# A change to a kernel

A Trainium2 kernel in raw Bass. Each change is traced through the code before it is run; then its result is given, and at the end why.

## The kernel

This version passes the check below.

~~~python
from contextlib import ExitStack
import concourse.bass as bass
from concourse import mybir
P = 128
QUAD = 32
WHOLE = 10
PE_TAKES = {"whole": 1.4, "group": 0.45, "fill": 1.1, "tiles": 0.33, "layer1": 2.6, "layer2": 1.75, "layer3": 0.45}
HANDS_TAKE = {"whole": 2.3, "group": 0.5, "fill": 0.35, "tiles": 0.55, "layer1": 0.6, "layer2": 0.4, "layer3": 0.3}
PACKING = 2.3
HAND_OVER = 0.25
GATHER, FIRST_LANDING = 1.038, 4.9
FIRST_TABLE, PREPARED = 7.75, 13.6
def plan_steps(ahead, n_whole, groups, n_chunks, n_fills):
    streams = [
        [("group", n) for n in range(len(groups))],
        [("fill", (c, f)) for c in range(n_chunks) for f in range(n_fills)],
        [(step, c) for c in range(n_chunks) for step in ("tiles", "layer1", "layer2", "layer3")],
        [("whole", (k, h)) for k in range(n_whole) for h in range(2)],
    ]
    gathers = [sum(end - first for _, first, end in groups[:n + 1]) for n in range(len(groups))]
    never = float("inf")
    now, hands = 0.0, PREPARED
    done = {}
    prepared = {(k, h): FIRST_TABLE + (PREPARED - FIRST_TABLE) * k / (ahead - 1) for k in range(ahead) for h in range(2)}
    plan, banks, half_done = [], [], False
    def ready(step, x):
        if step == "group":
            return never if half_done else FIRST_LANDING + GATHER * gathers[x]
        if step == "whole":
            return prepared[x]
        bank_free = done[banks[-2]] if step in ("fill", "tiles") and len(banks) > 1 else 0.0
        if step == "fill":
            needed = [("group", n) for n, (c, _, _) in enumerate(groups) if c == x[0]]
            if x[0] > 0:
                needed.append(("whole", (n_whole - 1, 1)))
        elif step == "tiles":
            needed = [("fill", (x, n_fills - 1))] + [("layer1", x - 1)] * (x > 0)
        else:
            needed = [({"layer1": "tiles", "layer2": "layer1", "layer3": "layer2"}[step], x)]
        return max([bank_free] + [done.get(s, never) for s in needed])
    while any(streams):
        best = min((stream for stream in streams if stream), key=lambda stream: max(now, ready(*stream[0])))
        step, x = best.pop(0)
        now = max(now, ready(step, x)) + PE_TAKES[step]
        if step == "whole":
            half_done = x[1] == 0
            done[step, x] = now + HAND_OVER + HANDS_TAKE["group"]
            if x[0] + ahead < n_whole:
                hands += HANDS_TAKE[step]
                prepared[x[0] + ahead, x[1]] = hands + HAND_OVER
        else:
            free = now if step == "group" else max(now, hands)
            done[step, x] = free + HANDS_TAKE[step] + 2 * HAND_OVER
            if step != "group":
                hands = free + HANDS_TAKE[step] + HAND_OVER
            if step == "fill" and x[1] == n_fills - 1:
                hands += PACKING
                done["fill", x] += PACKING
        if step in ("fill", "tiles"):
            banks.append((step, x))
        plan.append((step, x, round(now, 1)))
    return [(step, x) for step, x, _ in plan], plan
def slot_order(row_counts):
    small = sorted(range(len(row_counts)), key=lambda f: (row_counts[f], f))[:WHOLE]
    return sorted(small) + [f for f in range(len(row_counts)) if f not in small]
def pair_places(n_slots, at):
    places = []
    for j in range(1, n_slots, 2):
        places.append((j, at, j + 1))
        at += 2 * (j + 1)
    return places, at
def dlrm_tower_kernel(nc, dense, ids, ids_whole, tables, w1, b1, w2, b2, w3, out):
    F32, F32R, I32 = mybir.dt.float32, mybir.dt.float32r, mybir.dt.int32
    ALU, ACT = mybir.AluOpType, mybir.ActivationFunctionType
    NF = len(tables)
    NG = NF - WHOLE
    B, NDENSE = dense.shape
    H1, H2 = w2.shape
    CHUNKS = B // P
    T1, T2 = H1 // P, H2 // P
    SQ = P // QUAD
    NQ = P // SQ
    TG = 4
    GROUPS = [(c, first, min(first + TG, NF)) for c in range(CHUNKS)
              for first in range(WHOLE if c else 0, NF, TG)]
    B1 = B - P
    ROWBUFS = 2
    TABLEBUFS = 3
    PARTBUFS = 3
    AHEAD = PARTBUFS - 1
    FILLG = 8
    FILLS = NQ // FILLG
    TROWS = tables[0].shape[0]
    BLOCKS = -(-TROWS // P)
    TP = TROWS // BLOCKS
    assert all(t.shape[0] == TROWS for t in tables[:WHOLE]) and TP * BLOCKS == TROWS
    PLACES, NPACKED = pair_places(NF, NDENSE)
    KT = -(-NPACKED // P)
    KSIZE = [min(P, NPACKED - k * P) for k in range(KT)]
    HALF = T1 // 2
    assert HALF == T2 == 2 and NF <= QUAD and NF % 2 == 1
    ACT_BLOCKS = 2
    DVE_BLOCKS = BLOCKS - ACT_BLOCKS
    HALVES = [list(range(h * DVE_BLOCKS // 2, (h + 1) * DVE_BLOCKS // 2)) + [DVE_BLOCKS + h] for h in range(2)]
    assert ACT_BLOCKS == 2 and DVE_BLOCKS % 2 == 0
    plan = plan_steps(AHEAD, WHOLE, GROUPS, CHUNKS, FILLS)[0]
    turns = [(step, x[0] if step == "whole" else x) for step, x in plan
             if step == "group" or step == "whole" and x[1] == 1]
    def groups_of(c):
        return [n for n in range(len(GROUPS)) if GROUPS[n][0] == c]
    turn_at = {t: n for n, t in enumerate(turns)}
    fills = [(step, x) for step, x in plan if step in ("fill", "tiles")]
    fill_at = {t: n for n, t in enumerate(fills)}
    with ExitStack() as ctx:
        def sb(name, shape, dt=F32):
            return ctx.enter_context(nc.sbuf_tensor(name, shape, dt))
        def psum(name, shape):
            return ctx.enter_context(nc.psum_tensor(name, shape, F32))
        def sem(name):
            return ctx.enter_context(nc.semaphore(name))
        ids_sb = sb("ids_sb", [P, NF + (CHUNKS - 1) * NG], I32)
        ident = sb("ident", [P, P])
        rows = sb("rows", [P, ROWBUFS, NF, P])
        rows_t = sb("rows_t", [P, CHUNKS, P, QUAD])
        ids_wide = sb("ids_wide", [TP, TABLEBUFS, B1], I32)
        row_no = sb("row_no", [TP, BLOCKS])
        minus_row_no = sb("minus_row_no", [TP, BLOCKS])
        distance = sb("distance", [TP, ACT_BLOCKS, B1])
        table_sb = sb("table_sb", [TP, TABLEBUFS, BLOCKS * P])
        table_hi = sb("table_hi", [TP, PARTBUFS, BLOCKS * P], F32R)
        table_lo = sb("table_lo", [TP, PARTBUFS, BLOCKS * P], F32R)
        onehot = sb("onehot", [TP, PARTBUFS, BLOCKS, B1], F32R)
        prods = sb("prods", [P, NF, NQ])
        packed = sb("packed", [P, CHUNKS, NPACKED])
        packed_t = sb("packed_t", [P, KT, P])
        w1_sb = sb("w1_sb", [P, KT, H1])
        w2_sb = sb("w2_sb", [P, T1, H2])
        w3_sb = sb("w3_sb", [P, T2])
        b1_sb = sb("b1_sb", [P, T1])
        b2_sb = sb("b2_sb", [P, T2])
        h1_sb = sb("h1_sb", [P, T1, P])
        h2_sb = sb("h2_sb", [P, T2, P])
        y_sb = sb("y_sb", [1, B])
        turned_ps = [psum(f"turned_ps{i}", [P, TG, P]) for i in range(2)]
        ids_ps = [psum(f"ids_ps{i}", [P, B]) for i in range(2)]
        SPLIT_J = 1 + B // QUAD
        DVE_PLACES = [x for x in PLACES if x[0] < SPLIT_J]
        ACT_PLACES = [x for x in PLACES if x[0] >= SPLIT_J]
        prod_ps = [psum(f"prod_ps{i}", [P, 4, P]) for i in range(2)]
        mlp_ps = [psum("mlp_ps_dve", [P, 4, P]), psum("mlp_ps_act", [P, 4, P])]
        def flip_ps(c, i):
            return mlp_ps[i][:].rearrange("p a b -> p (a b)") if c == 0 else ids_ps[i][:]
        def mlp_bank(c, i):
            return turned_ps[i] if c == CHUNKS - 1 else mlp_ps[i]
        def h1_ps(c, t):
            return mlp_bank(c, t // HALF)[:, t % HALF, :]
        def h2_ps(c, u):
            return mlp_bank(c, u)[:, HALF, :]
        def y_ps(c):
            return mlp_bank(c, 0)[0:1, HALF + 1, :]
        ids_in = sem("ids_in")
        ids_wide_in = [sem(f"ids_wide_in{k}") for k in range(WHOLE)]
        table_in = [sem(f"table_in{k}") for k in range(WHOLE)]
        layer_in = sem("layer_in")
        ident_zero = sem("ident_zero")
        ident_ready = sem("ident_ready")
        row_no_ready = sem("row_no_ready")
        minus_row_no_ready = sem("minus_row_no_ready")
        pads_ready = sem("pads_ready")
        gathered = [sem(f"gathered_c{c}_s{first}") for c, first, _ in GROUPS]
        ids_placed = sem("ids_placed")
        hi_made = sem("hi_made")
        lo_made = sem("lo_made")
        distance_made = sem("distance_made")
        dve_onehot = sem("dve_onehot")
        act_onehot = sem("act_onehot")
        onehot_used = sem("onehot_used")
        turned = sem("turned")
        turn_copied = sem("turn_copied")
        filled = sem("filled")
        dve_fill = sem("dve_fill")
        act_fill = sem("act_fill")
        flipped = sem("flipped")
        dve_packed = sem("dve_packed")
        act_packed = sem("act_packed")
        tiles_copied = sem("tiles_copied")
        layer1 = sem("layer1")
        dve_h1 = sem("dve_h1")
        act_h1 = sem("act_h1")
        layer2 = sem("layer2")
        dve_h2 = sem("dve_h2")
        act_h2 = sem("act_h2")
        layer3 = sem("layer3")
        y_copied = sem("y_copied")
        y_out = sem("y_out")
        LAYER_IN = 16 * 6
        def wait(eng, semaphore, value):
            if value > 0:
                eng.wait_ge(semaphore, value)
        def bank(step, x):
            return prod_ps[fill_at[step, x] % 2]
        def fill_bank(x):
            return bank("fill", x)[:].rearrange("p a b -> p (a b)")[:, 0:FILLG * QUAD].rearrange(
                "p (m j) -> p m j", j=QUAD)
        def bank_free(eng, step, x):
            n = fill_at[step, x] - 2
            if n >= 0:
                before, y = fills[n]
                if before == "tiles":
                    eng.wait_ge(tiles_copied, y + 1)
                else:
                    eng.wait_ge((dve_fill, act_fill)[y[1] % 2], FILLS // 2 * y[0] + y[1] // 2 + 1)
        block = ctx.enter_context(nc.Block())
        @block.sync
        def _(sp):
            sp.dma_start(ids_sb[:], ids).then_inc(ids_in, 16)
            for k in range(WHOLE):
                if k >= TABLEBUFS:
                    sp.wait_ge(lo_made, k - TABLEBUFS + 1)
                    sp.wait_ge(ids_placed, k - TABLEBUFS + 1)
                    sp.wait_ge(distance_made, ACT_BLOCKS * (k - TABLEBUFS + 1))
                sp.dma_start(ids_wide[:, k % TABLEBUFS, :],
                             ids_whole[k:k + 1, :].to_broadcast([TP, B1])).then_inc(ids_wide_in[k], 16)
                sp.dma_start(table_sb[:, k % TABLEBUFS, :],
                             tables[k].rearrange("(p b) d -> p (b d)", b=BLOCKS)).then_inc(table_in[k], 16)
                if k == 4:
                    sp.dma_start(w1_sb[:], w1.rearrange("(k p) n -> p k n", p=P)).then_inc(layer_in, 16)
                    sp.dma_start(w2_sb[:], w2.rearrange("(t p) n -> p t n", p=P)).then_inc(layer_in, 16)
                    sp.dma_start(w3_sb[:], w3).then_inc(layer_in, 16)
                    sp.dma_start(b1_sb[:], b1).then_inc(layer_in, 16)
                    sp.dma_start(b2_sb[:], b2).then_inc(layer_in, 16)
                    sp.dma_start(packed[:, :, 0:NDENSE],
                                 dense.rearrange("(c p) k -> p c k", p=P)).then_inc(layer_in, 16)
            sp.wait_ge(y_copied, CHUNKS)
            sp.dma_start(out.rearrange("(a b) o -> a (b o)", a=1), y_sb[:]).then_inc(y_out, 16)
            sp.wait_ge(y_out, 16)
        @block.gpsimd
        def _(pool):
            nc.gpsimd.iota(row_no[:], pattern=[[1, BLOCKS]], base=0, channel_multiplier=BLOCKS,
                           allow_small_or_imprecise_dtypes=True).then_inc(row_no_ready, 1)
            nc.gpsimd.memset(ident[:], 0.0).then_inc(ident_zero, 1)
            pool.wait_ge(ident_zero, 1)
            nc.gpsimd.affine_select(out=ident[:], in_=ident[:], compare_op=ALU.not_equal, fill=1.0, base=0,
                                    pattern=[[-1, P]], channel_multiplier=1).then_inc(ident_ready, 1)
            pool.wait_ge(ids_in, 16)
            column = 0
            for n, (c, first, end) in enumerate(GROUPS):
                if c >= ROWBUFS:
                    pool.wait_ge(turned, 1 + max(m for m, (c1, first1, _) in enumerate(GROUPS)
                                                 if c1 == c - ROWBUFS and first1 < end))
                for slot in range(first, end):
                    nc.gpsimd.indirect_dma_start(
                        out=rows[:, c % ROWBUFS, slot, :], out_offset=None, in_=tables[slot][:, :],
                        in_offset=bass.IndirectOffsetOnAxis(ap=ids_sb[:, column:column + 1], axis=0)
                    ).then_inc(gathered[n], 16)
                    column += 1
        @block.tensor
        def _(pe):
            def turn_bank(n):
                if n >= 2:
                    pe.wait_ge(turn_copied, n - 1)
                return turned_ps[n % 2]
            def whole(x):
                k, h = x
                ps = turn_bank(turn_at["whole", k])
                pe.wait_ge(hi_made, k + 1)
                pe.wait_ge(lo_made, k + 1)
                for b in HALVES[h]:
                    if b < DVE_BLOCKS:
                        pe.wait_ge(dve_onehot, DVE_BLOCKS * k + b + 1)
                    else:
                        pe.wait_ge(act_onehot, ACT_BLOCKS * k + b - DVE_BLOCKS + 1)
                    for part in (table_hi, table_lo):
                        last = nc.tensor.matmul(
                            ps[:].rearrange("d a b -> d (a b)")[:, 0:B1],
                            part[:, k % PARTBUFS, b * P:(b + 1) * P], onehot[:, k % PARTBUFS, b, :],
                            start=(b == HALVES[0][0] and part is table_hi),
                            stop=(b == HALVES[1][-1] and part is table_lo))
                    last.then_inc(onehot_used, 1)
            def group(n):
                c, first, end = GROUPS[n]
                ps = turn_bank(turn_at["group", n])
                pe.wait_ge(gathered[n], 16 * (end - first))
                for slot in range(first, end):
                    last = nc.tensor.transpose(ps[:, slot - first, :], rows[:, c % ROWBUFS, slot, :], ident[:])
                last.then_inc(turned, 1)
            def fill(x):
                c, f = x
                if f == 0:
                    needed = [turn_at["group", n] for n in groups_of(c)]
                    if c > 0:
                        needed.append(turn_at["whole", WHOLE - 1])
                    pe.wait_ge(turn_copied, 1 + max(needed))
                bank_free(pe, "fill", x)
                for k in range(FILLG):
                    m = FILLG * f + k
                    for s in range(SQ):
                        sample = rows_t[:, c, SQ * m + s, :]
                        last = nc.tensor.matmul(fill_bank(x)[QUAD * s:QUAD * (s + 1), k, :], sample, sample,
                                                start=True, stop=True)
                last.then_inc(filled, 1)
            def tiles(c):
                bank_free(pe, "tiles", c)
                pe.wait_ge(dve_packed, c + 1)
                pe.wait_ge(act_packed, c + 1)
                if c == 0:
                    pe.wait_ge(layer_in, LAYER_IN)
                for k in range(KT):
                    last = nc.tensor.transpose(bank("tiles", c)[0:KSIZE[k], k, :],
                                               packed[:, c, k * P:k * P + KSIZE[k]], ident[:])
                last.then_inc(filled, 1)
            def layer1_(c):
                if c < CHUNKS - 1:
                    wait(pe, act_h2, c)
                    wait(pe, y_copied, c)
                else:
                    pe.wait_ge(turn_copied, len(turns))
                pe.wait_ge(tiles_copied, c + 1)
                for t in range(T1):
                    for k in range(KT):
                        last = nc.tensor.matmul(h1_ps(c, t), w1_sb[0:KSIZE[k], k, t * P:(t + 1) * P],
                                                packed_t[0:KSIZE[k], k, :], start=(k == 0), stop=(k == KT - 1))
                    if t % HALF == HALF - 1:
                        last.then_inc(layer1, 1)
            def layer2_(c):
                pe.wait_ge(dve_h1, c + 1)
                pe.wait_ge(act_h1, c + 1)
                for u in range(T2):
                    for t in range(T1):
                        last = nc.tensor.matmul(h2_ps(c, u), w2_sb[:, t, u * P:(u + 1) * P], h1_sb[:, t, :],
                                                start=(t == 0), stop=(t == T1 - 1))
                    last.then_inc(layer2, 1)
            def layer3_(c):
                pe.wait_ge(dve_h2, c + 1)
                pe.wait_ge(act_h2, c + 1)
                for u in range(T2):
                    last = nc.tensor.matmul(y_ps(c), w3_sb[:, u:u + 1], h2_sb[:, u, :],
                                            start=(u == 0), stop=(u == T2 - 1))
                last.then_inc(layer3, 1)
            pe.wait_ge(ident_ready, 1)
            pe.wait_ge(pads_ready, 1)
            steps = {"whole": whole, "group": group, "fill": fill, "tiles": tiles,
                     "layer1": layer1_, "layer2": layer2_, "layer3": layer3_}
            for step, x in plan:
                steps[step](x)
        def copy_fill(copy, x):
            samples = slice(x[1] * FILLG, (x[1] + 1) * FILLG)
            return copy(prods[:, 1:NF, samples].rearrange("p j m -> p m j"), fill_bank(x)[:, :, 1:NF])
        def copy_pairs(copy, c, i, j, at, width):
            first = QUAD * (j - (1, SPLIT_J)[i])
            return copy(packed[:, c, at:at + 2 * width].rearrange("p (a i) -> p a i", a=2),
                        flip_ps(c, i)[:, first:first + 2 * QUAD].rearrange("p (j i) -> p j i", i=QUAD)[:, :, 0:width])
        @block.vector
        def _(dve):
            def fill(x):
                c, f = x
                if f == 0:
                    wait(dve, flipped, 2 * c)
                if f % 2 == 0:
                    dve.wait_ge(filled, fill_at["fill", x] + 1)
                    copy_fill(nc.vector.tensor_copy, x).then_inc(dve_fill, 1)
                if f == FILLS - 1:
                    pack(c)
            def flip(c, i, first, end):
                at = QUAD * (first - (1, SPLIT_J)[i])
                nc.vector.transpose(flip_ps(c, i)[:, at:at + QUAD * (end - first)],
                                    prods[:, first:end, :].rearrange("p j m -> p (j m)")).then_inc(flipped, 1)
            def pack(c):
                dve.wait_ge(dve_fill, FILLS // 2 * (c + 1))
                dve.wait_ge(act_fill, FILLS // 2 * (c + 1))
                if c == 1:
                    dve.wait_ge(dve_onehot, DVE_BLOCKS * WHOLE)
                elif c > 1:
                    dve.wait_ge(act_packed, c)
                    dve.wait_ge(dve_packed, c)
                flip(c, 1, SPLIT_J, NF)
                flip(c, 0, 1, SPLIT_J)
                dve.wait_ge(flipped, 2 * c + 2)
                for place in DVE_PLACES:
                    last = copy_pairs(nc.vector.tensor_copy, c, 0, *place)
                last.then_inc(dve_packed, 1)
            def layer1_(c):
                wait(dve, layer2, 2 * c)
                dve.wait_ge(layer1, 2 * c + 1)
                for t in range(HALF):
                    last = nc.vector.tensor_scalar(h1_sb[:, t, :], h1_ps(c, t), b1_sb[:, t:t + 1], 0.0,
                                                   ALU.add, ALU.max)
                last.then_inc(dve_h1, 1)
            def layer2_(c):
                wait(dve, layer3, c)
                dve.wait_ge(layer2, T2 * c + 1)
                nc.vector.tensor_scalar(h2_sb[:, 0, :], h2_ps(c, 0), b2_sb[:, 0:1], 0.0,
                                        ALU.add, ALU.max).then_inc(dve_h2, 1)
            def layer3_(c):
                dve.wait_ge(layer3, c + 1)
                nc.vector.tensor_copy(y_sb[:, c * P:(c + 1) * P], y_ps(c)).then_inc(y_copied, 1)
            nc.vector.memset(rows_t[:, :, :, NF:QUAD].rearrange("d c b f -> d (c b) f"), 0.0).then_inc(pads_ready, 1)
            dve.wait_ge(row_no_ready, 1)
            def rest(k):
                dve.wait_ge(hi_made, k + 1)
                dve.wait_ge(table_in[k], 16)
                wait(dve, onehot_used, BLOCKS * (k - PARTBUFS + 1))
                nc.vector.tensor_tensor(table_lo[:, k % PARTBUFS, :], table_sb[:, k % TABLEBUFS, :],
                                        table_hi[:, k % PARTBUFS, :].bitcast(F32), ALU.subtract).then_inc(lo_made, 1)
            def onehots(k, h):
                dve.wait_ge(ids_placed, k + 1)
                for b in HALVES[h][:-1]:
                    nc.vector.tensor_scalar(onehot[:, k % PARTBUFS, b, :], ids_ps[k % 2][0:TP, 0:B1], row_no[:, b:b + 1],
                                            None, ALU.is_equal).then_inc(dve_onehot, 1)
            def whole(x):
                k, h = x[0] + AHEAD, x[1]
                if k < WHOLE:
                    if h == 0:
                        rest(k)
                    onehots(k, h)
            onehots(0, 0)
            rest(0)
            onehots(0, 1)
            for k in range(1, AHEAD):
                rest(k)
                onehots(k, 0)
                onehots(k, 1)
            steps = {"whole": whole, "fill": fill,
                     "layer1": layer1_, "layer2": layer2_, "layer3": layer3_}
            for step, x in plan:
                if (step, x) == ("fill", (0, 0)):
                    dve.wait_ge(layer_in, LAYER_IN)
                if step in steps:
                    steps[step](x)
        @block.scalar
        def _(act):
            def whole(x):
                k, h = x
                if k + AHEAD < WHOLE:
                    if h == 0:
                        split(k + AHEAD)
                    onehots(k + AHEAD, h)
                if h == 1:
                    act.wait_ge(onehot_used, BLOCKS * (k + 1))
                    nc.scalar.copy(rows_t[:, 1:, :, k].rearrange("d c b -> d (c b)"),
                                   turned_ps[turn_at["whole", k] % 2][:].rearrange("d a b -> d (a b)")[:, 0:B1]
                                   ).then_inc(turn_copied, 1)
            def group(n):
                c, first, end = GROUPS[n]
                act.wait_ge(turned, n + 1)
                nc.scalar.copy(rows_t[:, c, :, first:end],
                               turned_ps[turn_at["group", n] % 2][:, 0:end - first, :].rearrange("d f b -> d b f")
                               ).then_inc(turn_copied, 1)
            def split(k):
                act.wait_ge(ids_wide_in[k], 16)
                wait(act, dve_onehot, DVE_BLOCKS * (k - 1))
                nc.scalar.copy(ids_ps[k % 2][0:TP, 0:B1], ids_wide[:, k % TABLEBUFS, :]).then_inc(ids_placed, 1)
                act.wait_ge(table_in[k], 16)
                wait(act, onehot_used, BLOCKS * (k - PARTBUFS + 1))
                nc.scalar.copy(table_hi[:, k % PARTBUFS, :], table_sb[:, k % TABLEBUFS, :]).then_inc(hi_made, 1)
            def onehots(k, h):
                if h == 0:
                    wait(act, act_onehot, ACT_BLOCKS * k)
                    for i in range(ACT_BLOCKS):
                        b = DVE_BLOCKS + i
                        nc.scalar.activation(distance[:, i, :], ids_wide[:, k % TABLEBUFS, :], ACT.Abs,
                                             bias=minus_row_no[:, b:b + 1]).then_inc(distance_made, 1)
                act.wait_ge(distance_made, ACT_BLOCKS * k + h + 1)
                nc.scalar.activation(onehot[:, k % PARTBUFS, DVE_BLOCKS + h, :], distance[:, h, :], ACT.Relu,
                                     bias=1.0, scale=-1.0).then_inc(act_onehot, 1)
            def fill(x):
                c, f = x
                if f == 0:
                    wait(act, flipped, 2 * c)
                if f % 2 == 1:
                    act.wait_ge(filled, fill_at["fill", x] + 1)
                    copy_fill(nc.scalar.copy, x).then_inc(act_fill, 1)
                if f == FILLS - 1:
                    act.wait_ge(flipped, 2 * c + 1)
                    for place in ACT_PLACES:
                        last = copy_pairs(nc.scalar.copy, c, 1, *place)
                    last.then_inc(act_packed, 1)
            def tiles(c):
                wait(act, layer1, 2 * c)
                act.wait_ge(filled, fill_at["tiles", c] + 1)
                for k in range(KT):
                    last = nc.scalar.copy(packed_t[0:KSIZE[k], k, :], bank("tiles", c)[0:KSIZE[k], k, :])
                last.then_inc(tiles_copied, 1)
            def layer1_(c):
                wait(act, layer2, 2 * c)
                act.wait_ge(layer1, 2 * c + 2)
                for t in range(HALF, T1):
                    last = nc.scalar.activation(h1_sb[:, t, :], h1_ps(c, t), ACT.Relu, bias=b1_sb[:, t:t + 1])
                last.then_inc(act_h1, 1)
            def layer2_(c):
                wait(act, layer3, c)
                act.wait_ge(layer2, T2 * c + 2)
                nc.scalar.activation(h2_sb[:, 1, :], h2_ps(c, 1), ACT.Relu, bias=b2_sb[:, 1:2]).then_inc(act_h2, 1)
            act.wait_ge(row_no_ready, 1)
            nc.scalar.activation(minus_row_no[:], row_no[:], ACT.Identity, scale=-1.0).then_inc(minus_row_no_ready, 1)
            act.wait_ge(minus_row_no_ready, 1)
            for k in range(AHEAD):
                split(k)
                onehots(k, 0)
                onehots(k, 1)
            steps = {"whole": whole, "group": group, "fill": fill, "tiles": tiles, "layer1": layer1_, "layer2": layer2_}
            for n, (step, x) in enumerate(plan):
                if step == "fill" and x == (0, 0):
                    act.wait_ge(layer_in, LAYER_IN)
                if step in steps:
                    steps[step](x)
def kernel(**inputs):
    import numpy as np
    import concourse.bacc as bacc
    from concourse.bass_utils import run_bass_kernel_spmd
    a = {k: np.asarray(v) for k, v in inputs.items()}
    B, NF = a["ids"].shape
    order = slot_order([a[f"tbl_{f}"].shape[0] for f in range(NF)])
    ids = a["ids"][:, order].reshape(B // P, P // QUAD, QUAD, NF).transpose(0, 2, 1, 3).reshape(B // P, P, NF)
    n_dense = a["dense_ctx"].shape[1]
    places, n_packed = pair_places(NF, n_dense)
    n_rows = a["W_top1"].shape[0]
    w1 = np.zeros((-(-n_packed // P) * P, a["W_top1"].shape[1]), a["W_top1"].dtype)
    for first, at, width in places:
        for j in (first, first + 1):
            for i in range(j):
                lo, hi = sorted((order[i], order[j]))
                w1[at + (j - first) * width + i] = a["W_top1"][hi * (hi - 1) // 2 + lo]
    w1[:n_dense] = a["W_top1"][n_rows - n_dense:]
    arrays = {
        "dense": a["dense_ctx"],
        "ids": np.ascontiguousarray(np.concatenate([ids[0]] + [ids[c][:, WHOLE:] for c in range(1, B // P)], axis=1)),
        "ids_whole": np.ascontiguousarray(ids[1:, :, :WHOLE].transpose(2, 0, 1).reshape(WHOLE, B - P)),
        "w1": w1, "w2": a["W_top2"],
        "w3": np.ascontiguousarray(a["W_top3"].reshape(-1, P).T),
        "b1": np.ascontiguousarray(a["b_top1"].reshape(-1, P).T),
        "b2": np.ascontiguousarray(a["b_top2"].reshape(-1, P).T),
        **{f"tbl_{f}": a[f"tbl_{f}"] for f in range(NF)},
    }
    nc = bacc.Bacc("TRN2", target_bir_lowering=False, num_devices=1)
    ap = {k: nc.dram_tensor(f"in_{k}", v.shape, mybir.dt.from_np(v.dtype), kind="ExternalInput").ap()
          for k, v in arrays.items()}
    out = nc.dram_tensor("out_y", (B, 1), mybir.dt.float32, kind="ExternalOutput").ap()
    dlrm_tower_kernel(nc, ap["dense"], ap["ids"], ap["ids_whole"], [ap[f"tbl_{f}"] for f in order],
                      ap["w1"], ap["b1"], ap["w2"], ap["b2"], ap["w3"], out)
    r = run_bass_kernel_spmd(nc, [{f"in_{k}": v for k, v in arrays.items()}], core_ids=[0])
    return r.results[0]["out_y"]
~~~

## The check

Each version is built for the chip and then run in the instruction-level simulator with its race detector on. The run must end, and the outputs must be finite and agree with the reference within bounds. A version can fail by a data race, a semaphore race, a deadlock, NaN or inf, wrong values, a read of memory that it has not written, or a refusal by the build. The simulator fills memory that was never written with NaN and refuses most reads of bytes that still belong to an earlier tile. The race detector takes semaphore waits and drains, with what follows from them, as order. Queue order serves between TensorE's matmuls and transposes, except in the row-tile case below; on another engine it does not order a compute instruction's write after an earlier compute instruction's read, whatever the distance. It also counts as data races, when nothing orders them, two engines on one PSUM bank and 32-partition quadrant, reads included; two matmuls from different row tiles of one tiling mode into one bank and quadrant; and two Pool instructions in which different Q7 cores both read or both write the same 16 partitions, the cores being counted from each operand's start partition. A wait on an engine's compute instruction covers its earlier compute instructions. Most reads of SBUF or PSUM bytes last written under another tensor's name are refused, padding included.

## Change 1, to the kernel above

~~~diff
--- before.py
+++ after.py
@@ -8,6 +8,7 @@
 HANDS_TAKE = {"whole": 2.3, "group": 0.5, "fill": 0.35, "tiles": 0.55, "layer1": 0.6, "layer2": 0.4, "layer3": 0.3}
 PACKING = 2.3
 HAND_OVER = 0.25
+FINAL_MARGIN = 1.5
 GATHER, FIRST_LANDING = 1.038, 4.9
 FIRST_TABLE, PREPARED = 7.75, 13.6
 def plan_steps(ahead, n_whole, groups, n_chunks, n_fills):
@@ -38,8 +39,15 @@
         else:
             needed = [({"layer1": "tiles", "layer2": "layer1", "layer3": "layer2"}[step], x)]
         return max([bank_free] + [done.get(s, never) for s in needed])
+    final = FIRST_LANDING + GATHER * gathers[-1] + FINAL_MARGIN
+    def start(stream):
+        step, x = stream[0]
+        at = max(now, ready(step, x))
+        if step in ("layer1", "layer2") and x < n_chunks - 1 and streams[1] and at + PE_TAKES[step] > final:
+            return never
+        return at
     while any(streams):
-        best = min((stream for stream in streams if stream), key=lambda stream: max(now, ready(*stream[0])))
+        best = min((stream for stream in streams if stream), key=start)
         step, x = best.pop(0)
         now = max(now, ready(step, x)) + PE_TAKES[step]
         if step == "whole":
@@ -143,7 +151,7 @@
         y_sb = sb("y_sb", [1, B])
         turned_ps = [psum(f"turned_ps{i}", [P, TG, P]) for i in range(2)]
         ids_ps = [psum(f"ids_ps{i}", [P, B]) for i in range(2)]
-        SPLIT_J = 1 + B // QUAD
+        SPLIT_J = 13
         DVE_PLACES = [x for x in PLACES if x[0] < SPLIT_J]
         ACT_PLACES = [x for x in PLACES if x[0] >= SPLIT_J]
         prod_ps = [psum(f"prod_ps{i}", [P, 4, P]) for i in range(2)]
@@ -323,10 +331,11 @@
                     if t % HALF == HALF - 1:
                         last.then_inc(layer1, 1)
             def layer2_(c):
-                pe.wait_ge(dve_h1, c + 1)
-                pe.wait_ge(act_h1, c + 1)
+                pe.wait_ge(dve_h1, HALF * (c + 1))
                 for u in range(T2):
                     for t in range(T1):
+                        if u == 0 and t >= HALF:
+                            pe.wait_ge(act_h1, HALF * c + t - HALF + 1)
                         last = nc.tensor.matmul(h2_ps(c, u), w2_sb[:, t, u * P:(u + 1) * P], h1_sb[:, t, :],
                                                 start=(t == 0), stop=(t == T1 - 1))
                     last.then_inc(layer2, 1)
@@ -383,9 +392,8 @@
                 wait(dve, layer2, 2 * c)
                 dve.wait_ge(layer1, 2 * c + 1)
                 for t in range(HALF):
-                    last = nc.vector.tensor_scalar(h1_sb[:, t, :], h1_ps(c, t), b1_sb[:, t:t + 1], 0.0,
-                                                   ALU.add, ALU.max)
-                last.then_inc(dve_h1, 1)
+                    nc.vector.tensor_scalar(h1_sb[:, t, :], h1_ps(c, t), b1_sb[:, t:t + 1], 0.0,
+                                            ALU.add, ALU.max).then_inc(dve_h1, 1)
             def layer2_(c):
                 wait(dve, layer3, c)
                 dve.wait_ge(layer2, T2 * c + 1)
@@ -485,8 +493,8 @@
                 wait(act, layer2, 2 * c)
                 act.wait_ge(layer1, 2 * c + 2)
                 for t in range(HALF, T1):
-                    last = nc.scalar.activation(h1_sb[:, t, :], h1_ps(c, t), ACT.Relu, bias=b1_sb[:, t:t + 1])
-                last.then_inc(act_h1, 1)
+                    nc.scalar.activation(h1_sb[:, t, :], h1_ps(c, t), ACT.Relu,
+                                         bias=b1_sb[:, t:t + 1]).then_inc(act_h1, 1)
             def layer2_(c):
                 wait(act, layer3, c)
                 act.wait_ge(layer2, T2 * c + 2)
~~~

### Trace

1. Hunks, in order.
 - (a) `FINAL_MARGIN = 1.5`, a planner constant.
 - (b) `final` and `start(stream)`: a new sort key, so it can change the plan order of layer1/layer2 against the fills, and with it `turns`, `fills` and the bank parity of `prod_ps`.
 - (c) `SPLIT_J` from `1 + B // QUAD` to 13: moves places between DVE and ACT, and changes the columns of `flip_ps(c, i)`.
 - (d) PE `layer2_`: waits on `dve_h1` and `act_h1`.
 - (e) DVE `layer1_`: one `dve_h1` increment per t.
 - (f) ACT `layer1_`: one `act_h1` increment per t.

2. Names and order in the planner. `gathers`, `GATHER`, `FIRST_LANDING`, `ready` and `now` are all in scope. `start` reads `now` when called inside the loop, so it sees the current value. `streams[1]` is the fill list, emptied by `pop(0)`.

3. Can `min` pick a stream whose key is `never`? A layer is held only while fills remain. If the next fill is unready, it lacks a group or the last whole, so one of those streams is nonempty. A whole has a finite `prepared` entry, since (k,h) is set by (k-2,h). A group is `never` only when `half_done`, and then the whole stream still holds the second half. Once groups and wholes are gone, every fill is finite: its bank time is `done[banks[-2]]`, already recorded. No fill depends on a layer, so a finite key always exists and no layer is forced early.

4. Does the new order break a plan dependency on the engines? A likely new stretch is tiles(2), fill(3,0)..fill(3,3), layer1(2), layer2(2), layer3(2), tiles(3). Stream 2 keeps its internal order, and all three engines walk the same `plan`. PE layer1(2) waits on `act_h2`≥2, `y_copied`≥2 and `tiles_copied`≥3, all raised by earlier plan steps. DVE's `pack(3)` waits on `act_packed`≥3 and `dve_packed`≥3, from fill(2,3), and on the fill counts of its own step. It waits on no layer. DVE then reaches layer1(2), which PE issues without needing the packing. No cycle appears.

5. `prod_ps` banks under that order. fill(3,1) comes two after tiles(2) and shares its bank. `bank_free` reads the same reordered `fills` and takes `eng.wait_ge(tiles_copied, y + 1)`, that is 3. ACT tiles(2) waits `layer1`≥4, from layer1(1), earlier in the plan. For a fill predecessor such as (2,3): `act_fill` ≥ 2·2+1+1 = 6 when FILLS is 4 (NQ = 32, FILLG = 8), which is its own increment. The bank reuse follows from recomputed indices.

6. Other buffers across the moved fills. `prods` for chunk 3 is rewritten after `wait(..., flipped, 6)` on both engines. `packed` has a chunk axis. `packed_t` is rewritten by ACT tiles(3) after `layer1`≥6. Flips for c≥1 go to `ids_ps`, not `mlp_ps`, so a late layer1(2) in `mlp_ps` meets none of them. `flip_ps(0, i)` uses `mlp_ps`, but PE layer1(0) follows tiles(0), which waits on both packed semaphores. The last chunk's layers use `turned_ps` after `turn_copied` ≥ `len(turns)`.

7. `SPLIT_J = 13`: are the pairs still whole? Places start at odd j; j=11 covers 11 and 12, j=13 covers 13 and 14. DVE's last read is columns 320..384 of bank 0, within the 12·32 = 384 columns flipped. ACT's j=13 place starts at column 0 of its own bank. Each j is flipped once and each place copied once. Packed offsets come from `PLACES`, unchanged, so `w1` rows still match.

8. Do the columns fit? `flip_ps(0, i)` has 512 columns and `ids_ps` has B. Side 0 needs B ≥ 384; side 1 needs 32·(NF-13) ≤ B. The sizes B and NF come from inputs that are left out. `elif c > 1` and the earlier `1 + B // QUAD` suggest four chunks, B = 512, where the old value was 17. `ids_ps` holds B columns and, with eight PSUM tensors in the eight banks, one bank bounds B at 512. With B = 512, NF up to 29 fits: NF = 27 needs 448 columns and 29 exactly 512. Only NF = 31 would run over (576). This stays a residual risk, not a finding.

9. Ordering for the enlarged side 1. `flip(c, 1, ...)` goes first, and ACT waits `flipped` ≥ 2c+1 before any copy, so every column it reads is written. For c=1, `ids_ps` was last read by DVE one-hots; `dve.wait_ge(dve_onehot, DVE_BLOCKS * WHOLE)` covers the wider columns too. For c>1 `act_packed`≥c and `dve_packed`≥c cover both readers. DVE flipping bank 0 while ACT reads bank 1 involves separate tensors in separate banks; at B = 512 each is a full 2 KiB. DVE reads bank 0 only after `flipped` 2c+2.

10. `layer2_` counts. HALF = 2. DVE raises `dve_h1` by 2 per chunk: c=0 gives 2, c=1 gives 4, c=3 gives 8; PE waits 2, 4, 8. ACT raises `act_h1` at t=2 to 2c+1 and at t=3 to 2c+2; PE at u=0 waits `HALF*c + t - HALF + 1`: t=2 gives 2c+1, t=3 gives 2c+2. For c=3 those are 7 and 8. Nothing else waits on either semaphore. Each has one incrementing engine; the Trainium skill's PSUM page gives VectorE and ScalarE queues as strict FIFO, so no other increment can meet the intermediate value.

11. Does the earlier start of layer2 collide in PSUM? At u=0, t=0..1 PE writes `mlp_bank(c, 0)` while ACT may still read `h1_ps(c, 2)` and `h1_ps(c, 3)`, which sit in bank index t // 2 = 1. PE is in bank 0, whose DVE readers finished under `dve_h1` ≥ 2(c+1). u=1 writes bank 1 only after the u=0, t=3 wait has covered both ACT reads. The same holds for `turned_ps[0]` and `[1]` at the last chunk. `start=(t == 0)` for h2 clears written-bits of bank 0, but no h1 accumulation is open there. The skill's PSUM page makes the bank and quadrant the unit of collision, and they differ here.

12. Reuse of `h1_sb` by the next chunk: DVE and ACT layer1 still wait `layer2` ≥ 2c, after both u passes. `then_inc` now hangs on each producing instruction, with no change of operands, so legality is unaffected.

13. Weighing. The riskiest new access is PE's u=0 write to the layer bank beside ACT's remaining h1 reads. It is closed by `h1_ps` placing t≥2 in the other bank and by the `act_h1` wait at t=3 before u=1. The reordered plan is closed by `bank_free` and the `flipped` waits. What remains is the fixed 13 against unseen sizes, which fits for the most plausible shapes. The forecast is a pass.

Verdict before the run: it passes the check (chance of passing: 88 in 100).

### Result

The version passed the check.

## Why change 1 passed

A near version failed with a data race:

~~~text
PsumBankConflict: PSUM bank conflict (core 0): PE WRITE(mlp_ps_dve) and the earlier DVE READ(mlp_ps_dve) both use PSUM bank 6, partitions 0-31, and nothing orders them: the earlier instruction is DVE instruction #93 and engine PE is only synchronized with DVE instructions through #92.
[cut]
~~~

From that version to this one:

~~~diff
--- before.py
+++ after.py
@@ -332,14 +332,12 @@
                         last.then_inc(layer1, 1)
             def layer2_(c):
-                for t in range(T1):
-                    if t < HALF:
-                        pe.wait_ge(dve_h1, HALF * c + t + 1)
-                    else:
-                        pe.wait_ge(act_h1, HALF * c + t - HALF + 1)
-                    for u in range(T2):
+                pe.wait_ge(dve_h1, HALF * (c + 1))
+                for u in range(T2):
+                    for t in range(T1):
+                        if u == 0 and t >= HALF:
+                            pe.wait_ge(act_h1, HALF * c + t - HALF + 1)
                         last = nc.tensor.matmul(h2_ps(c, u), w2_sb[:, t, u * P:(u + 1) * P], h1_sb[:, t, :],
                                                 start=(t == 0), stop=(t == T1 - 1))
-                        if t == T1 - 1:
-                            last.then_inc(layer2, 1)
+                    last.then_inc(layer2, 1)
             def layer3_(c):
                 pe.wait_ge(dve_h2, c + 1)
~~~

The easiest place to break is PE's first layer2 matmul. `h2_ps(c, 0)` shares a bank with `h1_ps(c, 0)` and `h1_ps(c, 1)`, which DVE reads in two instructions that now increment `dve_h1` separately. Here `pe.wait_ge(dve_h1, HALF * (c + 1))` covers both reads before any write to that bank. ACT's reads of `h1_ps(c, 2)` and `h1_ps(c, 3)` lie in the other bank; the last `act_h1` wait, for 2c+2, comes before the `u == 1` pass writes there.

The near version waited `HALF * c + t + 1`, so at t=0 only for DVE's first read, then wrote `h2_ps(c, 0)`. The message fits: PE is synchronized "through #92", and the unordered reader of `mlp_ps_dve` is DVE #93, likely the second `tensor_scalar` of `layer1_`. That loop also wrote `h2_ps(c, 1)` at t=0 without an `act_h1` wait; the message as printed, which is cut, names only the pair on `mlp_ps_dve`.

The deciding rule, given by the message and the Trainium skill's PSUM page, is that two engines on one bank and quadrant need order, reads included and whatever the columns. On the chip the skill gives `PSUM_COLLISION`; that is not run here.

The trace in hindsight. The forecast was right. Step 11 decided it: `dve_h1` ≥ 2(c+1) covers both DVE readers of bank index 0, and the u=0, t=3 wait, 2c+2, covers both ACT readers before u=1; step 10's counts recompute.

Step 8 rested on sizes left out ("Only NF = 31 would run over"): 32·(31−13) = 576 against 512 is right for B = 512, and the pass settles that the actual sizes fit. Step 4's stretch ("A likely new stretch") was a guess at the plan; the pass shows that the plan actually built neither deadlocks nor races in the simulator.

To carry over. When one completion increment is split into one per instruction so that a consumer starts earlier, list every read in each PSUM bank the consumer writes and check that its waits before its first write there cover them all, not only the operand it needs.
